# A change to a kernel

A Trainium2 kernel in raw Bass. Each change is traced through the code before it is run; then its result is given, and at the end why.

## The inputs

From the reference program:

~~~python
kernel_name = 'mk_prb_d2_jaxref_r8_cc28c2'
~~~

The reference program's inputs, by name, type and shape:

~~~text
L0_attn_x: float32 [4, 256, 256]
L0_attn_in_proj_w: float32 [1160, 256]
L0_attn_conv_w: float32 [640, 4]
L0_attn_conv_b: float32 [640]
L0_attn_dt_bias: float32 [8]
L0_attn_A_log: float32 [8]
L0_attn_D: float32 [8]
L0_attn_norm_w: float32 [512]
L0_attn_out_proj_w: float32 [256, 512]
L0_ffn_ln1_w: float32 [256]
L0_ffn_wq: float32 [256, 2048]
L0_ffn_wk: float32 [256, 512]
L0_ffn_wv: float32 [256, 512]
L0_ffn_wo: float32 [2048, 256]
L0_ffn_ln2_w: float32 [256]
L0_ffn_gate_w: float32 [256, 8]
L0_ffn_w1: float32 [8, 256, 1024]
L0_ffn_w2: float32 [8, 1024, 256]
L0_ffn_w3: float32 [8, 256, 1024]
L1_attn_in_proj_w: float32 [256, 1344]
L1_attn_conv_w: float32 [768, 4]
L1_attn_conv_b: float32 [768]
L1_attn_A_log: float32 [64]
L1_attn_D: float32 [64]
L1_attn_dt_bias: float32 [64]
L1_attn_norm_w: float32 [512]
L1_attn_out_proj_w: float32 [512, 256]
L1_ffn_gate_w: float32 [16, 256]
L1_ffn_w_gate: float32 [16, 176, 256]
L1_ffn_w_up: float32 [16, 176, 256]
L1_ffn_w_down: float32 [16, 256, 176]
~~~

## The kernel

This version passes the check below. Parts that the changes do not touch are left out, as marked.

~~~python
from contextlib import ExitStack
import numpy as np
import concourse.bass as bass
from concourse import mybir
from concourse.alu_op_type import AluOpType as ALU
F32 = mybir.dt.float32
F32R = mybir.dt.float32r
BF16 = mybir.dt.bfloat16
ACT = mybir.ActivationFunctionType
X = mybir.AxisListType.X
P = 128
B, S, H = 4, 256, 256
T = B * S
KH = H // P
HALF = 512
NHALF = T // HALF
TT = T // P
# ... lines 18 to 21 left out
NHQ, NKV, D = 32, 8, 64
QT = NHQ * D // P
KT = NKV * D // P
X0, F0, TOP0 = 8, 1024, 2
# ... lines 26 to 33 left out
def half(hf):
    return slice(hf * HALF, (hf + 1) * HALF)
# ... lines 36 to 40 left out
def wait_after(eng, sem, n):
    if not (isinstance(n, int) and n <= 0):
        eng.wait_ge(sem, n)
def product3(nc, out, w_hi, w_lo, x_hi, x_lo, start, stop):
    nc.tensor.matmul(out, w_hi, x_hi, start=start, stop=False)
    nc.tensor.matmul(out, w_hi, x_lo, start=False, stop=False)
    return nc.tensor.matmul(out, w_lo, x_hi, start=False, stop=stop)
def norm_phase(nc, new, name, src, dst, ones, eps, centred, weight=None, hi=None, lo=None, ready=None):
    n = src.shape[1]
    width = n * P
    with ExitStack() as ctx:
        sb, sem = new(ctx)
# ... lines 53 to 144 left out
def mixer_project(nc, new, name, w_dram, cw_dram, xn_hi, xn_lo, conv_outs, gate_s, dt, cp, dt_rows, tiles, mup, dcol, bias_col, da_dram,
# ... lines 146 to 149 left out
    with ExitStack() as ctx:
        sb, sem = new(ctx)
# ... lines 152 to 248 left out
def turn_phase(nc, new, name, conv_x, bt, dt, cp, DT, x_tok, b_tok, dt_tok, cp_tok, ident):
    n, nh = bt.shape[0], DT.stop - DT.start
    with ExitStack() as ctx:
        sb, sem = new(ctx)
# ... lines 253 to 284 left out
def scan0_phase(nc, new, conv_x, bt, ct, x_tok, b_tok, dt_tok, cp_tok, da_dram, delta_dram, d_col, gate_s, y_t, ident):
    with ExitStack() as ctx:
        sb, sem = new(ctx)
# ... lines 288 to 298 left out
        through = sb("through", [P, NH0, P0])
# ... lines 300 to 303 left out
        ps_o = ctx.enter_context(nc.psum_tensor("s0_o", [P, HALF], F32))
        ps_t = ctx.enter_context(nc.psum_tensor("s0_t", [P, 2, HALF], F32))
# ... lines 306 to 363 left out
        def _(dve):
            dve.wait_ge(ld_delta, 16)
            for b, first, last in turns(dve, B):
                for c in range(2):
# ... lines 368 to 375 left out
                    nc.vector.tensor_tensor(m[:, c], decay[:, c], ps_g[:, c, 0:Q0].unsqueeze(1).to_broadcast([P, NH0, Q0]),
                                            ALU.mult).then_inc(m_made, 1)
                    if c == 0:
                        dve.wait_ge(xd_made, 2 * b + 1)
                        nc.vector.tensor_tensor(xdec[:], xd[:, 0], decay[:, 0, :, Q0 - 1:Q0].to_broadcast([P, NH0, P0]),
                                                ALU.mult).then_inc(xdec_made, 1)
                dve.wait_ge(o_made, b + 1)
                nc.vector.tensor_tensor(through[:], ps_o[:].rearrange("p (h q) -> p h q", q=P0),
                                        cp_tok[:, bass.ds(2 * b + 1, 1), :].rearrange("p a h -> p (a h)").unsqueeze(2).to_broadcast([P, NH0, P0]),
                                        ALU.mult).then_inc(o_scaled, 1)
# ... lines 386 to 388 left out
                nc.vector.tensor_tensor(y_tok[:, 1], ps_y[:, 1], through[:].rearrange("p h q -> p (h q)"), ALU.add).then_inc(y_kept, 1)
# ... lines 390 to 396 left out
def router_phase(nc, new, name, h_t, gw, lower, w_dram, ident, X_, TOP, renorm):
    with ExitStack() as ctx:
        sb, sem = new(ctx)
# ... lines 400 to 408 left out
        ps_t = ctx.enter_context(nc.psum_tensor(name + "_ps_t", [P, NHALF, HALF], F32))
        logits, shifted, exped, weighed, turned, copied, sent, chain = (
            sem(s) for s in ("logits", "shifted", "exped", "weighed", "turned", "copied", "sent", "chain"))
# ... lines 412 to 424 left out
        def _(act):
# ... lines 426 to 428 left out
            nc.scalar.activation(w_t[:].rearrange("e (a t) -> e a t", a=NHALF), ps_t[0:X_], ACT.Copy).then_inc(copied, 1)
# ... lines 430 to 435 left out
        def _(dve):
# ... lines 437 to 446 left out
            nc.vector.tensor_tensor(d[:], l3, mx[:].unsqueeze(2).to_broadcast(wide), ALU.subtract).then_inc(shifted, 1)
# ... lines 448 to 464 left out
def split_phase(nc, new, src, hi, lo):
    with ExitStack() as ctx:
        sb, sem = new(ctx)
        his = sem("his")
        block = ctx.enter_context(nc.Block())
        @block.scalar
        def _(act):
            for hf in range(NHALF):
                nc.scalar.activation(hi[:, :, half(hf)], src[:, :, half(hf)], ACT.Copy).then_inc(his, 1)
# ... lines 474 to 478 left out
def mixer_out_phase(nc, new, name, y_t, w_dram, addends, dst):
    n = y_t.shape[1]
    with ExitStack() as ctx:
        sb, sem = new(ctx)
# ... lines 483 to 488 left out
        loaded, w_his, y_his, w_los, y_los, made, chain = (
            sem(s) for s in ("loaded", "w_his", "y_his", "w_los", "y_los", "made", "chain"))
# ... lines 491 to 495 left out
        def _(act):
            for hf in range(NHALF):
                nc.scalar.activation(y_hi[:, :, half(hf)], y_t[:, :, half(hf)], ACT.Copy).then_inc(y_his, 1)
                if hf == 0:
                    act.wait_ge(loaded, 16)
                    nc.scalar.activation(w_hi[:], w_raw[:], ACT.Copy).then_inc(w_his, 1)
        @block.gpsimd
        def _(pool):
            pool.wait_ge(w_his, 1)
            nc.gpsimd.tensor_tensor(w_lo[:], w_raw[:], w_hi[:].bitcast(F32), ALU.subtract).then_inc(w_los, 1)
# ... lines 506 to 517 left out
        def _(dve):
            for hf in range(NHALF):
                dve.wait_ge(y_his, hf + 1)
                nc.vector.tensor_tensor(y_lo[:, :, half(hf)], y_t[:, :, half(hf)], y_hi[:, :, half(hf)].bitcast(F32),
                                        ALU.subtract).then_inc(y_los, 1)
            done = 0
            for hf in range(NHALF):
                for m in range(KH):
                    dve.wait_ge(made, hf * KH + m + 1)
                    for i, a in enumerate(addends):
                        src = ps[:, m, hf] if i == 0 else dst[:, m, half(hf)]
                        nc.vector.tensor_tensor(dst[:, m, half(hf)], src, a[:, m, half(hf)], ALU.add).then_inc(chain, 1)
                        done += 1
                        dve.wait_ge(chain, done)
def keys_values_phase(nc, new, io, hn_hi, hn_lo, kz, v_tok):
    with ExitStack() as ctx:
        sb, sem = new(ctx)
# ... lines 535 to 538 left out
        loaded, w_his, w_los, made, low_took, high_took, v_took, zeroed = (
            sem(s) for s in ("loaded", "w_his", "w_los", "made", "low_took", "high_took", "v_took", "zeroed"))
# ... lines 541 to 543 left out
        def _(sp):
            sp.dma_start(w_raw[:, 0], io["wk"].rearrange("(k p) n -> p k n", p=P)).then_inc(loaded, 16)
            sp.dma_start(w_raw[:, 1], io["wv"].rearrange("(k p) n -> p k n", p=P)).then_inc(loaded, 16)
# ... lines 547 to 551 left out
        def _(pe):
            pe.wait_ge(w_los, 1)
            for n in range(nk + TT):
# ... lines 555 to 557 left out
                for k in range(KH):
                    if n < nk:
                        f = slice(n // 2 * P, (n // 2 + 1) * P)
                        mm = product3(nc, ps[:, n % 8], w_hi[:, 0, k, f], w_lo[:, 0, k, f],
                                      hn_hi[:, k, half(n % 2)], hn_lo[:, k, half(n % 2)], k == 0, k == KH - 1)
                    else:
                        tok = slice((n - nk) * P, (n - nk + 1) * P)
                        mm = product3(nc, ps[:, n % 8], hn_hi[:, k, tok], hn_lo[:, k, tok],
                                      w_hi[:, 1, k], w_lo[:, 1, k], k == 0, k == KH - 1)
                mm.then_inc(made, 1)
        @block.scalar
        def _(act):
            act.wait_ge(loaded, 32)
            nc.scalar.activation(w_hi[:], w_raw[:], ACT.Copy).then_inc(w_his, 1)
            for n in range(nk):
                act.wait_ge(made, n + 1)
                nc.scalar.activation(kz[0:D, 0, n // 2, half(n % 2)], ps[0:D, n % 8], ACT.Copy).then_inc(low_took, 1)
            for t in range(0, TT, 2):
                act.wait_ge(made, nk + t + 1)
                nc.scalar.activation(v_tok[:, t, :], ps[:, (nk + t) % 8], ACT.Copy).then_inc(v_took, 1)
        @block.vector
        def _(dve):
            dve.wait_ge(w_his, 1)
            nc.vector.tensor_tensor(w_lo[:], w_raw[:], w_hi[:].bitcast(F32), ALU.subtract).then_inc(w_los, 1)
            for n in range(nk):
                dve.wait_ge(made, n + 1)
                nc.vector.tensor_copy(kz[D:P, 1, n // 2, half(n % 2)], ps[D:P, n % 8]).then_inc(high_took, 1)
            for t in range(1, TT, 2):
                dve.wait_ge(made, nk + t + 1)
# ... lines 587 to 593 stand in the diff
        wq_hi, wo_hi = sb("wq_hi", [P, 2, KH, P], F32R), sb("wo_hi", [P, 2, H], F32R)
        wq_lo, wo_lo = sb("wq_lo", [P, 2, KH, P], F32R), sb("wo_lo", [P, 2, H], F32R)
        q = sb("q", [P, 2, T])
        vs = sb("vs", [P, TT, P])
        probs = sb("probs", [P, 2, 6 * P])
        pt_a = sb("pt_a", [P, 2, 2, 2 * P])
# ... lines 600 to 635 stand in the diff
                pool.wait_ge(wq_his, NI * m + i + 1)
                nc.gpsimd.tensor_tensor(wq_lo[:, i % 2], wq_raw[:, i % 2], wq_hi[:, i % 2].bitcast(F32), ALU.subtract).then_inc(wq_los, 1)
# ... lines 638 to 686 stand in the diff
                s0 = ps_s0[:, b % 2, 0:2 * P].rearrange("p (h k) -> p h k", h=2)
                kzm = kz[:, :, bass.ds(m, 1), :].rearrange("p h a t -> p h (a t)")
                nc.tensor.matmul(s1, q[:, i % 2, tok + P:tok + S], kzm[:, :, tok:tok + S], start=True, stop=False)
                nc.tensor.matmul(s1[:, :, P:], ident_bf, mask_bf.unsqueeze(1).to_broadcast(both), start=False, stop=True)
                nc.tensor.matmul(s0, q[:, i % 2, tok:tok + P], kzm[:, :, tok:tok + P], start=True, stop=False)
                nc.tensor.matmul(s0, ident_bf, mask_bf.unsqueeze(1).to_broadcast(both), start=False, stop=True).then_inc(s_made, 1)
            def turn(m, i, b):
                u = NU * m + 4 * i + b
                p = probs[:, b % 2]
                pe.wait_ge(p_made, u + 1)
                wait_after(pe, pta_copied, u)
                for h in range(2):
# ... lines 699 to 766 stand in the diff
                parts = ((ps_s1[:, b % 2, 0:2 * P], 0, 2 * P), (ps_s1[:, b % 2, 2 * P:4 * P], 2 * P, 2 * P),
                         (ps_s0[:, b % 2, 0:P], 4 * P, P), (ps_s0[:, b % 2, P:2 * P], 5 * P, P))
                for n, (src, c, w) in enumerate(parts):
                    op = nc.scalar.activation(probs[:, b % 2, c:c + w], src, ACT.Exp, bias=nb[:, b % 2, n:n + 1], scale=SCALE,
                                              accum_out=rs[:, b % 2, n:n + 1])
                op.then_inc(exp_made, 1)
            def take_pt(m, i, b):
# ... lines 774 to 808 stand in the diff
                nc.vector.reduce_max(mx[:, b % 2, 0:2], ps_s1[:, b % 2].rearrange("p (h k) -> p h k", h=2), axis=X)
# ... lines 810 to 859 stand in the diff
        self.nc, self.w_dram, self.func, self.t_hi, self.t_lo, self.acc = nc, w_dram, func, t_hi, t_lo, acc
        self.raw_ab, self.raw_c = sb("raw_ab", [P, 2, 2, H]), sb("raw_c", [P, 2, H])
        self.ab_hi, self.ab_lo = sb("ab_hi", [P, 2, 2, H], F32R), sb("ab_lo", [P, 2, 2, H], F32R)
        self.c_hi, self.c_lo = sb("c_hi", [P, 2, H], F32R), sb("c_lo", [P, 2, H], F32R)
        self.r, self.rc, self.g = sb("r", [P, 2, HALF]), sb("rc", [P, 2, HALF]), sb("g", [P, 2, HALF])
        self.g_hi, self.g_lo = sb("g_hi", [P, 2, HALF], F32R), sb("g_lo", [P, 2, HALF], F32R)
        self.ps_u = ctx.enter_context(nc.psum_tensor(name + "_u", [P, 2, HALF], F32))
        self.ps_v = ctx.enter_context(nc.psum_tensor(name + "_v", [P, 2, HALF], F32))
        self.ps_y = ctx.enter_context(nc.psum_tensor(name + "_y", [P, KH, HALF], F32))
        self.ld_ab, self.ld_c = [sem("ld_ab0"), sem("ld_ab1")], [sem("ld_c0"), sem("ld_c1")]
        (self.ab_his, self.ab_los, self.c_his, self.c_los, self.u_made, self.r_made, self.rc_made, self.g_made, self.g_his,
         self.g_los, self.y_made, self.y_added, self.cleared) = (
            sem(s) for s in ("ab_his", "ab_los", "c_his", "c_los", "u_made", "r_made", "rc_made", "g_made", "g_his", "g_los",
                             "y_made", "y_added", "cleared"))
    def load(self, sp, t, j):
        src = self.w_dram[bass.ds(2 * t + j, 1)].rearrange("a p j n -> p (a j) n")
        wait_after(sp, self.ab_los, 2 * t + j - 1)
        sp.dma_start(self.raw_ab[:, j], src[:, 0:2]).then_inc(self.ld_ab[j], 16)
        wait_after(sp, self.c_los, 2 * t + j - 1)
        sp.dma_start(self.raw_c[:, j], src[:, 2]).then_inc(self.ld_c[j], 16)
    def up(self, pe, t, s):
        nc, (hf, j), n = self.nc, divmod(s, 2), 4 * t + s
# ... lines 882 to 884 left out
        for ps, i in ((self.ps_u, 0), (self.ps_v, 1)):
            for k in range(KH):
                f = slice(k * P, (k + 1) * P)
                mm = product3(nc, ps[:, j], self.ab_hi[:, j, i, f], self.ab_lo[:, j, i, f],
                              self.t_hi[:, k, half(hf)], self.t_lo[:, k, half(hf)], k == 0, k == KH - 1)
        mm.then_inc(self.u_made, 1)
    def down(self, pe, t, s):
        nc, (hf, j), n = self.nc, divmod(s, 2), 4 * t + s
# ... lines 893 to 897 left out
        for d in range(KH):
            f = slice(d * P, (d + 1) * P)
# ... lines 900 to 911 left out
    def split_ab_hi(self, act, t, j):
        act.wait_ge(self.ld_ab[j], 16 * (t + 1))
        wait_after(act, self.u_made, 4 * t - 1 + j)
        self.nc.scalar.activation(self.ab_hi[:, j], self.raw_ab[:, j], ACT.Copy).then_inc(self.ab_his, 1)
    def split_c_hi(self, act, t, j):
        act.wait_ge(self.ld_c[j], 16 * (t + 1))
        wait_after(act, self.y_made, 4 * t - 1 + j)
        self.nc.scalar.activation(self.c_hi[:, j], self.raw_c[:, j], ACT.Copy).then_inc(self.c_his, 1)
    def act_step(self, act, t, s, first, last):
# ... lines 921 to 927 left out
        wait_after(act, self.rc_made, n - 1)
# ... lines 929 to 933 left out
        self.nc.scalar.activation(self.g_hi[:, j], self.g[:, j], ACT.Copy).then_inc(self.g_his, 1)
    def split_c_lo(self, pool, t, j):
        pool.wait_ge(self.c_his, 2 * t + j + 1)
        self.nc.gpsimd.tensor_tensor(self.c_lo[:, j], self.raw_c[:, j], self.c_hi[:, j].bitcast(F32),
                                     ALU.subtract).then_inc(self.c_los, 1)
    def pool_step(self, pool, t, s, router):
        (hf, j), n = divmod(s, 2), 4 * t + s
        pool.wait_ge(self.r_made, n + 1)
        self.nc.gpsimd.tensor_tensor(self.rc[:, j], self.r[:, j], router, ALU.mult).then_inc(self.rc_made, 1)
        if s < 2:
            self.split_c_lo(pool, t, s)
    def dve_start(self, dve):
        self.nc.vector.memset(self.acc[:], 0.0).then_inc(self.cleared, 1)
        dve.wait_ge(self.cleared, 1)
    def split_ab_lo(self, dve, t, j):
        dve.wait_ge(self.ab_his, 2 * t + j + 1)
        self.nc.vector.tensor_tensor(self.ab_lo[:, j], self.raw_ab[:, j], self.ab_hi[:, j].bitcast(F32),
                                     ALU.subtract).then_inc(self.ab_los, 1)
    def add_y(self, dve, t, hf):
        dve.wait_ge(self.y_made, 4 * t + 2 * hf + 2)
        op = self.nc.vector.tensor_tensor(self.acc[:, :, half(hf)], self.ps_y[:], self.acc[:, :, half(hf)], ALU.add)
        op.then_inc(self.y_added, 1)
    def dve_step(self, dve, t, s, first, last):
        nc, j, n = self.nc, s % 2, 4 * t + s
        if s == 0 and first:
            self.split_ab_lo(dve, t, 0)
            self.split_ab_lo(dve, t, 1)
        if s >= 2 and not last:
            self.split_ab_lo(dve, t + 1, s - 2)
        if s == 3:
            self.add_y(dve, t, 0)
        if s == 1 and not first:
            self.add_y(dve, t - 1, 1)
        dve.wait_ge(self.rc_made, n + 1)
        nc.vector.tensor_tensor(self.g[:, j], self.rc[:, j], self.ps_v[:, j], ALU.mult).then_inc(self.g_made, 1)
        dve.wait_ge(self.g_his, n + 1)
        nc.vector.tensor_tensor(self.g_lo[:, j], self.g[:, j], self.g_hi[:, j].bitcast(F32), ALU.subtract).then_inc(self.g_los, 1)
    def dve_end(self, dve, t):
        self.add_y(dve, t, 1)
def experts0_phase(nc, new, io, t_hi, t_lo, cw_dram, moe_t):
    NT = FT0 // 2
# ... lines 975 to 995 stand in the diff
        @block.tensor
        def _(pe):
            for e, first, last in turns(pe, X0):
                for t in range(NT):
                    for s in range(4):
                        x.pe_step(pe, NT * e + t, s, first and t == 0)
# ... lines 1002 to 1020 stand in the diff
            for e, first, last in turns(dve, X0):
                for t in range(NT):
                    for s in range(4):
                        x.dve_step(dve, NT * e + t, s, first and t == 0, last and t == NT - 1)
            x.dve_end(dve, NT * X0 - 1)
def router_segments(q):
    out, p = [], 0
    while p < P:
        e = (q * P + p) // F1
        stop = min(P, (e + 1) * F1 - q * P)
        out.append((e, p, stop))
        p = stop
    return out if len(out) > 1 else [(out[0][0], 0, P // 2), (out[0][0], P // 2, P)]
def experts1_phase(nc, new, io, t_hi, t_lo, cw_dram, moe_t):
    NT = FT1 // 2
    with ExitStack() as ctx:
        sb, sem = new(ctx)
        x = Experts(nc, ctx, new, "x1", io["x1_w"], ACT.Silu, t_hi, t_lo, moe_t)
        router = sb("router", [P, 2, T])
        ld_router = [sem("ld_router0"), sem("ld_router1")]
        nc.scalar.preload_act_table(ACT.Silu)
        block = ctx.enter_context(nc.Block())
        @block.sync
        def _(sp):
            for t in range(NT):
                for j in range(2):
                    x.load(sp, t, j)
                    if t > 0:
                        sp.wait_ge(x.rc_made, 4 * (t - 1) + 3 + j)
                    for e, a, z in router_segments(2 * t + j):
                        sp.dma_start(router[a:z, j], cw_dram[e:e + 1].partition_broadcast(z - a)).then_inc(ld_router[j], 16)
        @block.tensor
        def _(pe):
            for t, first, last in turns(pe, NT):
                for s in range(4):
                    x.pe_step(pe, t, s, first)
            x.pe_end(pe, NT - 1)
# ... lines 1058 to 1063 left out
        def _(pool):
            for t, first, last in turns(pool, NT):
                for s in range(4):
                    if s < 2:
                        pool.wait_ge(ld_router[s], 32 * (t + 1))
# ... lines 1069 to 1076 left out
def scan1_phase(nc, new, conv_x, bt, ct, x_tok, b_tok, dt_tok, cp_tok, da_dram, tot_dram, delta_dram, d_col, y_t, ident):
    with ExitStack() as ctx:
        sb, sem = new(ctx)
# ... lines 1080 to 1091 left out
        through = sb("through", [P, E1])
# ... lines 1093 to 1096 left out
        ps_o = ctx.enter_context(nc.psum_tensor("s1_o", [P, HALF], F32))
        ps_t = ctx.enter_context(nc.psum_tensor("s1_t", [P, HALF], F32))
        (tot_sent, ld_delta, ld_tot, ld_da, staged, g_made, scanned, m_made, xd_made, xbd_made, xdec_made, y_made, s_made, decayed,
         s_kept, o_made, o_scaled, y_kept, turned, y_out, cleared, state_clear) = (sem(s) for s in (
# ... lines 1101 to 1105 left out
        def _(sp):
            def load_decays(c):
                for b in range(B):
                    sp.dma_start(da[b * Q1:(b + 1) * Q1, :],
                                 da_dram[bass.ds(c * B + b, 1)].rearrange("c h l -> c (h l)").partition_broadcast(Q1)).then_inc(ld_da, 16)
# ... lines 1111 to 1114 left out
            sp.dma_start(tot[:].rearrange("p c n -> p (c n)"),
                         tot_dram.rearrange("(o c) h -> o (c h)", o=1).partition_broadcast(P)).then_inc(ld_tot, 16)
# ... lines 1117 to 1120 left out
        def _(pool):
            nc.gpsimd.memset(xbd[:], 0.0).then_inc(cleared, 1)
            nc.gpsimd.memset(state[:], 0.0).then_inc(state_clear, 1)
            for c, first, last in turns(pool, NC1):
                wait_after(pool, s_made, c)
                wait_after(pool, o_made, c)
# ... lines 1127 to 1129 left out
                nc.gpsimd.tensor_copy(bs[:], b_tok[:, bass.ds(c, 1), :].rearrange("p a n -> p (a n)")).then_inc(staged, 1)
                pool.wait_ge(o_made, c + 1)
                pool.wait_ge(ld_tot, 16)
                st = state[:].rearrange("n b (h q) -> n (b h) q", q=P1)
                nc.gpsimd.tensor_tensor(st, st, tot[:, bass.ds(c, 1), :].rearrange("p a n -> p (a n)").unsqueeze(2).to_broadcast([P, B * NH1, P1]),
                                        ALU.mult).then_inc(decayed, 1)
        @block.tensor
        def _(pe):
            for c, first, last in turns(pe, NC1):
                pe.wait_ge(staged, c + 1)
                for b in range(B):
                    rows = slice(b * Q1, (b + 1) * Q1)
# ... lines 1142 to 1145 left out
                for b in range(B):
                    rows = slice(b * Q1, (b + 1) * Q1)
                    mm = nc.tensor.matmul(ps_o[rows, :], cts[:, rows], state[:, b], start=True, stop=True, tile_position=(0, b * Q1))
                mm.then_inc(o_made, 1)
                pe.wait_ge(xdec_made, c + 1)
                for b in range(B):
                    rows = slice(b * Q1, (b + 1) * Q1)
                    mm = nc.tensor.matmul(ps_s[:, b], bs[rows, :], xdec[rows].rearrange("p h q -> p (h q)"), start=True, stop=True,
                                          tile_position=(b * Q1, 0))
                mm.then_inc(s_made, 1)
# ... lines 1156 to 1167 left out
        def _(act):
            act.wait_ge(cleared, 1)
            for c, first, last in turns(act, NC1):
                act.wait_ge(xd_made, c + 1)
                for b in range(B):
                    rows = slice(b * Q1, (b + 1) * Q1)
# ... lines 1174 to 1176 left out
        def _(dve):
            dve.wait_ge(ld_delta, 16)
            for c, first, last in turns(dve, NC1):
                dve.wait_ge(ld_da, 64 * (c + 1))
                nc.vector.tensor_tensor_scan(decay[:].rearrange("p h l -> p (h l)"), da[:], delta[:], 0.0,
                                             ALU.mult, ALU.add).then_inc(scanned, 1)
                nc.vector.tensor_tensor(xd[:], x_tok[:, bass.ds(c, 1), :].rearrange("p a (h q) -> p (a h) q", q=P1),
                                        dt_tok[:, bass.ds(c, 1), :].rearrange("p a h -> p (a h)").unsqueeze(2).to_broadcast([P, NH1, P1]),
                                        ALU.mult).then_inc(xd_made, 1)
                dve.wait_ge(xd_made, c + 1)
                dve.wait_ge(scanned, c + 1)
                nc.vector.tensor_tensor(xdec[:], xd[:], decay[:, :, Q1 - 1:Q1].to_broadcast([P, NH1, P1]),
                                        ALU.mult).then_inc(xdec_made, 1)
                dve.wait_ge(g_made, c + 1)
                nc.vector.tensor_tensor(m[:], decay[:], ps_g[:, 0:Q1].unsqueeze(1).to_broadcast([P, NH1, Q1]),
                                        ALU.mult).then_inc(m_made, 1)
                dve.wait_ge(o_made, c + 1)
                nc.vector.tensor_tensor(through[:].rearrange("p (h q) -> p h q", q=P1), ps_o[:].rearrange("p (h q) -> p h q", q=P1),
                                        cp_tok[:, bass.ds(c, 1), :].rearrange("p a h -> p (a h)").unsqueeze(2).to_broadcast([P, NH1, P1]),
                                        ALU.mult).then_inc(o_scaled, 1)
                dve.wait_ge(s_made, c + 1)
# ... lines 1198 to 1203 left out
                for hq in range(HQ):
                    for b in range(B):
                        rows, cols = slice(b * Q1, (b + 1) * Q1), slice(hq * P, (hq + 1) * P)
# ... lines 1207 to 1229 left out
def program(nc, io, out):
    count = [0]
    def new(ctx):
        count[0] += 1
        n = count[0]
        def sb(name, shape, dt=F32):
            return ctx.enter_context(nc.sbuf_tensor(f"t{n}_{name}", shape, dt))
        mine = []
        def sem(name):
            mine.append(nc.alloc_semaphore(f"s{n}_{name}"))
            return mine[-1]
# ... lines 1241 to 1246 left out
    with ExitStack() as whole:
        sb, sem = new(whole)
# ... lines 1249 to 1313 left out
        with ExitStack() as layer:
            sbl, _ = new(layer)
            attn_t = sbl("attn_t", [P, KH, T])
            with ExitStack() as att:
                sba, _ = new(att)
                hn = sba("hn", [P, KH, T])
                hn_hi, hn_lo = sba("hn_hi", [P, KH, T], F32R), sba("hn_lo", [P, KH, T], F32R)
                kz, v_tok = sba("kz", [P, 2, KT, T]), sba("v_tok", [P, TT, NKV * D])
# ... lines 1322 to 1405 left out
    a["wq_tiles"] = np.ascontiguousarray(wq.transpose(2, 1, 0, 3))
    a["wo_tiles"] = np.ascontiguousarray(g["L0_ffn_wo"].reshape(NHQ, D, H)[order].reshape(QT, P, H))
# ... lines 1408 to 1423 left out
def build(nc, arrays):
    io = {k: nc.dram_tensor(f"in_{k}", v.shape, mybir.dt.from_np(v.dtype), kind="ExternalInput").ap() for k, v in arrays.items()}
# ... lines 1426 to 1436 left out
~~~

## The check

Each version is built for the chip and then run in the instruction-level simulator with its race detector on. The run must end, and the outputs must be finite and agree with the reference within bounds. A version can fail by a data race, a semaphore race, a deadlock, NaN or inf, wrong values, a read of memory that it has not written, or a refusal by the build. The simulator fills memory that was never written with NaN and refuses most reads of bytes that still belong to an earlier tile.

## Change 1, to the kernel above

~~~diff
--- before.py
+++ after.py
@@ -587,7 +587,9 @@
                 nc.vector.tensor_copy(v_tok[:, t, :], ps[:, (nk + t) % 8])
 def attention_phase(nc, new, io, hn_hi, hn_lo, kz, v_tok, attn_t, ident, ident_bf, mask_bf):
     SCALE = float(D) ** -0.5
-    NI, NU = 4, 16
+    NI = NHQ // NKV
+    NU = NI * B
+    AHEAD = 2
     with ExitStack() as ctx:
         sb, sem = new(ctx)
         wq_raw, wo_raw = sb("wq_raw", [P, 2, KH, P]), sb("wo_raw", [P, 2, H])
@@ -600,36 +602,41 @@
         pt_b = sb("pt_b", [P, 2, 2, P])
         mx, nb = sb("mx", [P, 2, 4]), sb("nb", [P, 2, 4])
         rs, ri = sb("rs", [P, 2, 4]), sb("ri", [P, 2, 4])
-        o_t = sb("o_t", [P, 2, T])
         o_hi, o_lo = sb("o_hi", [P, 2, T], F32R), sb("o_lo", [P, 2, T], F32R)
-        ps_a = ctx.enter_context(nc.psum_tensor("at_a", [P, 2, HALF], F32))
+        ps_a = ctx.enter_context(nc.psum_tensor("at_a", [P, HALF], F32))
         ps_s1 = ctx.enter_context(nc.psum_tensor("at_s1", [P, 2, HALF], F32))
         ps_s0 = ctx.enter_context(nc.psum_tensor("at_s0", [P, 2, HALF], F32))
         ps_t = ctx.enter_context(nc.psum_tensor("at_t", [P, 2, HALF], F32))
+        ps_o = ctx.enter_context(nc.psum_tensor("at_o", [P, HALF], F32))
         ld_q, ld_o = [sem("ld_q0"), sem("ld_q1")], [sem("ld_o0"), sem("ld_o1")]
-        (wq_his, wq_los, wo_his, wo_los, q_made, q_low, q_high, v_staged, s_made, maxed, nb_made, exp_made,
-         inverted, p_made, ta_made, tb_made, pta_copied, ptb_copied, o_made, o_copied, o_his, o_los, wo_made, wo_taken,
-         cleared) = (
-            sem(s) for s in ("wq_his", "wq_los", "wo_his", "wo_los", "q_made", "q_low", "q_high", "v_staged",
-                             "s_made", "maxed", "nb_made", "exp_made", "inverted", "p_made", "ta_made", "tb_made",
-                             "pta_copied", "ptb_copied", "o_made", "o_copied", "o_his", "o_los", "wo_made", "wo_taken",
-                             "cleared"))
+        (wq_his, wq_los, wo_his, wo_los, q_made, q_taken, v_staged, s_made, maxed, nb_made, exp_made, inverted, p_made,
+         ta_made, tb_made, pta_copied, ptb_copied, o_made, o_his, o_los, wo_made, wo_taken, cleared) = (
+            sem(s) for s in ("wq_his", "wq_los", "wo_his", "wo_los", "q_made", "q_taken", "v_staged", "s_made", "maxed",
+                             "nb_made", "exp_made", "inverted", "p_made", "ta_made", "tb_made", "pta_copied",
+                             "ptb_copied", "o_made", "o_his", "o_los", "wo_made", "wo_taken", "cleared"))
         nc.scalar.preload_act_table(ACT.Exp)
         block = ctx.enter_context(nc.Block())
+        def later(m, i, b, n):
+            k = 4 * i + b + n
+            if k >= NU:
+                m, k = m + 1, k - NU
+            return None if isinstance(m, int) and m >= KT else (m, k // B, k % B)
+        def next_tile(m, i, n):
+            u = later(m, i, 0, n * B)
+            return u and u[:2]
         @block.sync
         def _(sp):
-            def load(j, i, wait):
-                if wait:
-                    wait_after(sp, wq_los, j - 1)
-                sp.dma_start(wq_raw[:, i % 2], io["wq_tiles"][bass.ds(j, 1)].rearrange("a p k n -> p (a k) n")).then_inc(ld_q[i % 2], 16)
-                if wait:
-                    wait_after(sp, wo_los, j - 1)
-                sp.dma_start(wo_raw[:, i % 2], io["wo_tiles"][bass.ds(j, 1)].rearrange("a p n -> p (a n)")).then_inc(ld_o[i % 2], 16)
+            def load(m, i):
+                j, slot = NI * m + i, i % 2
+                wait_after(sp, wq_los, j - 1)
+                sp.dma_start(wq_raw[:, slot], io["wq_tiles"][bass.ds(j, 1)].rearrange("a p k n -> p (a k) n")).then_inc(ld_q[slot], 16)
+                wait_after(sp, wo_los, j - 1)
+                sp.dma_start(wo_raw[:, slot], io["wo_tiles"][bass.ds(j, 1)].rearrange("a p n -> p (a n)")).then_inc(ld_o[slot], 16)
             for i in range(NI):
-                load(i, i, i >= 2)
+                load(0, i)
             with sp.Fori(1, KT) as m:
                 for i in range(NI):
-                    load(NI * m + i, i, True)
+                    load(m, i)
         @block.gpsimd
         def _(pool):
             def split_q(m, i):
@@ -638,49 +645,51 @@
             def split_o(m, i):
                 pool.wait_ge(wo_his, NI * m + i + 1)
                 nc.gpsimd.tensor_tensor(wo_lo[:, i % 2], wo_raw[:, i % 2], wo_hi[:, i % 2].bitcast(F32), ALU.subtract).then_inc(wo_los, 1)
-            def normalize(m, i, b):
-                u = NU * m + 4 * i + b
-                wait_after(pool, inverted, u + 1)
-                p = probs[:, b % 2]
-                p1 = p[:, 0:4 * P].rearrange("p (h k) -> p h k", h=2)
-                nc.gpsimd.tensor_tensor(p1, p1, ri[:, b % 2, 0:2].unsqueeze(2).to_broadcast([P, 2, 2 * P]), ALU.mult)
-                for n in (2, 3):
-                    p0 = p[:, (2 + n) * P:(3 + n) * P]
-                    op = nc.gpsimd.tensor_scalar(p0, p0, ri[:, b % 2, n:n + 1], None, ALU.mult)
-                op.then_inc(p_made, 1)
+            def stage_v(m, b):
+                wait_after(pool, o_made, NU * m - B + b + 1)
+                nc.gpsimd.tensor_copy(vs[:, 2 * b:2 * b + 2], v_tok[:, 2 * b:2 * b + 2, bass.ds(m * P, P)]).then_inc(v_staged, 1)
+            split_q(0, 0)
+            split_q(0, 1)
+            for b in range(B):
+                stage_v(0, b)
             for m, first, last in turns(pool, KT):
-                split_q(m, 0)
-                wait_after(pool, o_made, NU * m)
-                nc.gpsimd.tensor_copy(vs[:], v_tok[:, :, bass.ds(m * P, P)]).then_inc(v_staged, 1)
                 for i in range(NI):
-                    for b in range(B):
-                        normalize(m, i, b)
-                        if b == 0:
-                            if i + 1 < NI:
-                                split_q(m, i + 1)
-                            split_o(m, i)
+                    split_o(m, i)
+                    ahead = next_tile(m, i, 2)
+                    if ahead:
+                        split_q(*ahead)
+                    if i == NI - 1 and not last:
+                        for b in range(B):
+                            stage_v(m + 1, b)
         @block.tensor
         def _(pe):
-            def q_proj(m, i):
+            def project_q(m, i, hf):
                 j = NI * m + i
-                pe.wait_ge(wq_los, j + 1)
-                wait_after(pe, q_low, j)
-                wait_after(pe, q_high, j)
-                wait_after(pe, wo_taken, 4 * (NI * m + max(i - 1, 0)))
-                for hf in range(NHALF):
-                    for k in range(KH):
-                        mm = product3(nc, ps_a[:, hf], wq_hi[:, i % 2, k], wq_lo[:, i % 2, k],
-                                      hn_hi[:, k, half(hf)], hn_lo[:, k, half(hf)], k == 0, k == KH - 1)
-                    mm.then_inc(q_made, 1)
+                if hf == 0:
+                    pe.wait_ge(wq_los, j + 1)
+                wait_after(pe, q_taken, 2 * j + hf)
+                wait_after(pe, wo_taken, 4 * (j - 2) + 2 * (hf + 1))
+                for k in range(KH):
+                    mm = product3(nc, ps_a[:], wq_hi[:, i % 2, k], wq_lo[:, i % 2, k],
+                                  hn_hi[:, k, half(hf)], hn_lo[:, k, half(hf)], k == 0, k == KH - 1)
+                mm.then_inc(q_made, 1)
+            def project_o(m, i, hf, d, queries):
+                j = NI * m + i
+                if hf == 0 and d == 0:
+                    pe.wait_ge(wo_los, j + 1)
+                if d == 0:
+                    pe.wait_ge(o_los, 4 * j + 2 * hf + 2)
+                wait_after(pe, wo_taken, 4 * j + 2 * hf + d)
+                if d == 0 and queries:
+                    pe.wait_ge(q_taken, 2 * (j + 2) + (1 if hf else 0))
+                f = slice(d * P, (d + 1) * P)
+                product3(nc, ps_a[:], wo_hi[:, i % 2, f], wo_lo[:, i % 2, f],
+                         o_hi[:, i % 2, half(hf)], o_lo[:, i % 2, half(hf)], True, True).then_inc(wo_made, 1)
             def scores(m, i, b):
                 u = NU * m + 4 * i + b
-                if b == 0:
-                    pe.wait_ge(q_low, NI * m + i + 1)
-                    pe.wait_ge(q_high, NI * m + i + 1)
-                if i or b > 1:
-                    wait_after(pe, exp_made, u - 1)
-                else:
-                    wait_after(pe, exp_made, NU * m)
+                if b % 2 == 0:
+                    pe.wait_ge(q_taken, 2 * (NI * m + i) + b // 2 + 1)
+                wait_after(pe, exp_made, u - 1)
                 both = [P, 2, P]
                 tok = b * S
                 s1 = ps_s1[:, b % 2].rearrange("p (h k) -> p h k", h=2)
@@ -699,68 +708,64 @@
                     nc.tensor.transpose(ps_t[:, 0, 2 * h * P:(2 * h + 1) * P], p[:, (4 + h) * P:(5 + h) * P], ident)
                     mm = nc.tensor.transpose(ps_t[:, 0, (2 * h + 1) * P:(2 * h + 2) * P], p[:, 2 * h * P:(2 * h + 1) * P], ident)
                 mm.then_inc(ta_made, 1)
-                wait_after(pe, o_copied, u)
+                wait_after(pe, ptb_copied, u)
                 for h in range(2):
                     mm = nc.tensor.transpose(ps_t[:, 1, h * P:(h + 1) * P], p[:, (2 * h + 1) * P:(2 * h + 2) * P], ident)
                 mm.then_inc(tb_made, 1)
             def heads_out(m, i, b):
                 u = NU * m + 4 * i + b
+                if i == 0:
+                    pe.wait_ge(v_staged, B * m + b + 1)
                 pe.wait_ge(pta_copied, u + 1)
                 pe.wait_ge(ptb_copied, u + 1)
+                wait_after(pe, o_los, u)
                 for h in range(2):
                     rows = slice(h * D, (h + 1) * D)
-                    nc.tensor.matmul(ps_t[rows, 1, 2 * P:4 * P], vs[:, 2 * b, rows], pt_a[:, b % 2, h], start=True, stop=False)
-                    mm = nc.tensor.matmul(ps_t[rows, 1, 3 * P:4 * P], vs[:, 2 * b + 1, rows], pt_b[:, b % 2, h], start=False, stop=True)
+                    nc.tensor.matmul(ps_o[rows, 0:2 * P], vs[:, 2 * b, rows], pt_a[:, b % 2, h], start=True, stop=False)
+                    mm = nc.tensor.matmul(ps_o[rows, P:2 * P], vs[:, 2 * b + 1, rows], pt_b[:, b % 2, h], start=False, stop=True)
                 mm.then_inc(o_made, 1)
-            def project(m, i):
-                j = NI * m + i
-                pe.wait_ge(wo_los, j + 1)
-                pe.wait_ge(o_los, j + 1)
-                wait_after(pe, q_low, NI * m + min(i + 2, NI))
-                wait_after(pe, q_high, NI * m + min(i + 2, NI))
-                for n in range(4):
-                    d, hf = n // 2, n % 2
-                    wait_after(pe, wo_taken, 4 * j + max(n - 1, 0))
-                    f = slice(d * P, (d + 1) * P)
-                    product3(nc, ps_a[:, hf], wo_hi[:, i % 2, f], wo_lo[:, i % 2, f],
-                             o_hi[:, i % 2, half(hf)], o_lo[:, i % 2, half(hf)], True, True).then_inc(wo_made, 1)
+            for hf in range(NHALF):
+                project_q(0, 0, hf)
+            for b in range(AHEAD):
+                scores(0, 0, b)
             for m, first, last in turns(pe, KT):
-                q_proj(m, 0)
-                pe.wait_ge(v_staged, m + 1)
-                scores(m, 0, 0)
                 for i in range(NI):
                     for b in range(B):
-                        if b == 1 and i + 1 < NI:
-                            q_proj(m, i + 1)
-                        if b + 1 < B:
-                            scores(m, i, b + 1)
-                        elif i + 1 < NI:
-                            scores(m, i + 1, 0)
                         turn(m, i, b)
+                        following = next_tile(m, i, 1)
+                        if b % 2 == 0 and following:
+                            project_q(*following, b // 2)
+                        done = None
+                        if b == 1 and not (first and i == 0):
+                            done = ((m, i - 1) if i else (m - 1, NI - 1)) + (1,)
+                        if b == 3:
+                            done = (m, i, 0)
+                        if done:
+                            project_o(*done, 0, following)
+                        unit = later(m, i, b, AHEAD)
+                        if unit:
+                            scores(*unit)
+                        if done:
+                            project_o(*done, 1, following)
                         heads_out(m, i, b)
-                        if b == 0 and i > 0:
-                            project(m, i - 1)
-                project(m, NI - 1)
+            for d in range(KH):
+                project_o(KT - 1, NI - 1, 1, d, None)
         @block.scalar
         def _(act):
             def split_q(m, i):
                 j = NI * m + i
                 act.wait_ge(ld_q[i % 2], 16 * (NI // 2 * m + i // 2 + 1))
-                if i >= 2:
-                    wait_after(act, q_made, 2 * (j - 1))
+                wait_after(act, q_made, 2 * (j - 1))
                 nc.scalar.activation(wq_hi[:, i % 2], wq_raw[:, i % 2], ACT.Copy).then_inc(wq_his, 1)
             def split_o(m, i):
                 j = NI * m + i
                 act.wait_ge(ld_o[i % 2], 16 * (NI // 2 * m + i // 2 + 1))
-                if i >= 2:
-                    wait_after(act, wo_made, 4 * (j - 1))
-                else:
-                    wait_after(act, wo_made, 4 * NI * m)
+                wait_after(act, wo_made, 4 * (j - 1))
                 nc.scalar.activation(wo_hi[:, i % 2], wo_raw[:, i % 2], ACT.Copy).then_inc(wo_his, 1)
-            def take_q(m, i):
+            def take_q(m, i, hf):
                 j = NI * m + i
-                act.wait_ge(q_made, 2 * j + 2)
-                nc.scalar.activation(q[:, i % 2, half(1)], ps_a[:, 1], ACT.Copy).then_inc(q_high, 1)
+                act.wait_ge(q_made, 2 * j + hf + 1)
+                nc.scalar.activation(q[:, i % 2, half(hf)], ps_a[:], ACT.Copy).then_inc(q_taken, 1)
             def exps(m, i, b):
                 u = NU * m + 4 * i + b
                 wait_after(act, nb_made, u + 1)
@@ -774,35 +779,33 @@
                 u = NU * m + 4 * i + b
                 act.wait_ge(ta_made, u + 1)
                 nc.scalar.activation(pt_a[:, b % 2].rearrange("p h q -> p (h q)"), ps_t[:, 0], ACT.Copy).then_inc(pta_copied, 1)
-            def split_out(m, i):
-                act.wait_ge(o_copied, NU * m + 4 * (i + 1))
-                nc.scalar.activation(o_hi[:, i % 2], o_t[:, i % 2], ACT.Copy).then_inc(o_his, 1)
+            def take_o(m, i, b):
+                u = NU * m + 4 * i + b
+                act.wait_ge(o_made, u + 1)
+                nc.scalar.activation(o_hi[:, i % 2, b * S:(b + 1) * S], ps_o[:, 0:2 * P], ACT.Copy).then_inc(o_his, 1)
+            split_q(0, 0)
+            split_q(0, 1)
+            for hf in range(NHALF):
+                take_q(0, 0, hf)
+            for b in range(AHEAD):
+                exps(0, 0, b)
             for m, first, last in turns(act, KT):
-                split_q(m, 0)
-                take_q(m, 0)
-                exps(m, 0, 0)
                 for i in range(NI):
                     for b in range(B):
-                        if b == 0:
-                            if i + 1 < NI:
-                                split_q(m, i + 1)
+                        take_pt(m, i, b)
+                        following, ahead = next_tile(m, i, 1), next_tile(m, i, 2)
+                        if b % 2 == 0 and following:
+                            take_q(*following, b // 2)
+                        if b == 1 and ahead:
+                            split_q(*ahead)
+                        if b == 1:
                             split_o(m, i)
-                        if b == 1 and i + 1 < NI:
-                            take_q(m, i + 1)
-                        if b + 1 < B:
-                            exps(m, i, b + 1)
-                        elif i + 1 < NI:
-                            exps(m, i + 1, 0)
-                        if b == 0 and i > 0:
-                            split_out(m, i - 1)
-                        take_pt(m, i, b)
-                split_out(m, NI - 1)
+                        unit = later(m, i, b, AHEAD)
+                        if unit:
+                            exps(*unit)
+                        take_o(m, i, b)
         @block.vector
         def _(dve):
-            def take_q(m, i):
-                j = NI * m + i
-                dve.wait_ge(q_made, 2 * j + 1)
-                nc.vector.tensor_copy(q[:, i % 2, half(0)], ps_a[:, 0]).then_inc(q_low, 1)
             def maxima(m, i, b):
                 u = NU * m + 4 * i + b
                 dve.wait_ge(s_made, u + 1)
@@ -810,50 +813,49 @@
                 nc.vector.reduce_max(mx[:, b % 2, 2:4], ps_s0[:, b % 2, 0:2 * P].rearrange("p (h k) -> p h k", h=2), axis=X).then_inc(maxed, 1)
                 dve.wait_ge(maxed, u + 1)
                 nc.vector.tensor_scalar(nb[:, b % 2], mx[:, b % 2], -SCALE, None, ALU.mult).then_inc(nb_made, 1)
-            def invert(m, i, b):
+            def normalize(m, i, b):
                 u = NU * m + 4 * i + b
                 dve.wait_ge(exp_made, u + 1)
                 nc.vector.reciprocal(ri[:, b % 2], rs[:, b % 2]).then_inc(inverted, 1)
+                dve.wait_ge(inverted, u + 1)
+                for n, (c, w) in enumerate(((0, 2 * P), (2 * P, 2 * P), (4 * P, P), (5 * P, P))):
+                    p = probs[:, b % 2, c:c + w]
+                    op = nc.vector.tensor_scalar(p, p, ri[:, b % 2, n:n + 1], None, ALU.mult)
+                op.then_inc(p_made, 1)
             def take_pt(m, i, b):
                 u = NU * m + 4 * i + b
                 dve.wait_ge(tb_made, u + 1)
                 nc.vector.tensor_copy(pt_b[:, b % 2].rearrange("p h q -> p (h q)"), ps_t[:, 1, 0:2 * P]).then_inc(ptb_copied, 1)
-            def take_o(m, i, b):
+            def split_o(m, i, b):
                 u = NU * m + 4 * i + b
-                dve.wait_ge(o_made, u + 1)
-                nc.vector.tensor_copy(o_t[:, i % 2, b * S:(b + 1) * S], ps_t[:, 1, 2 * P:4 * P]).then_inc(o_copied, 1)
-            def split_out(m, i):
-                dve.wait_ge(o_his, NI * m + i + 1)
-                nc.vector.tensor_tensor(o_lo[:, i % 2], o_t[:, i % 2], o_hi[:, i % 2].bitcast(F32), ALU.subtract).then_inc(o_los, 1)
-            def take_projection(m, i):
+                dve.wait_ge(o_his, u + 1)
+                o = (slice(None), i % 2, slice(b * S, (b + 1) * S))
+                nc.vector.tensor_tensor(o_lo[o], ps_o[:, 0:2 * P], o_hi[o].bitcast(F32), ALU.subtract).then_inc(o_los, 1)
+            def take_projection(m, i, hf):
                 j = NI * m + i
-                for n in range(4):
-                    d, hf = n // 2, n % 2
-                    dve.wait_ge(wo_made, 4 * j + n + 1)
-                    nc.vector.tensor_tensor(attn_t[:, d, half(hf)], ps_a[:, hf], attn_t[:, d, half(hf)], ALU.add).then_inc(wo_taken, 1)
+                for d in range(KH):
+                    dve.wait_ge(wo_made, 4 * j + 2 * hf + d + 1)
+                    nc.vector.tensor_tensor(attn_t[:, d, half(hf)], ps_a[:],
+                                            attn_t[:, d, half(hf)], ALU.add).then_inc(wo_taken, 1)
             nc.vector.memset(attn_t[:], 0.0).then_inc(cleared, 1)
             dve.wait_ge(cleared, 1)
+            for b in range(AHEAD):
+                maxima(0, 0, b)
+                normalize(0, 0, b)
             for m, first, last in turns(dve, KT):
-                take_q(m, 0)
-                maxima(m, 0, 0)
-                invert(m, 0, 0)
                 for i in range(NI):
                     for b in range(B):
-                        last = i + 1 == NI and b + 1 == B
-                        ni, nb_ = (i, b + 1) if b + 1 < B else (i + 1, 0)
-                        if b == 1 and i + 1 < NI:
-                            take_q(m, i + 1)
-                        if not last:
-                            maxima(m, ni, nb_)
                         take_pt(m, i, b)
-                        if not last:
-                            invert(m, ni, nb_)
-                        take_o(m, i, b)
-                        if b == 0 and i > 0:
-                            split_out(m, i - 1)
-                            take_projection(m, i - 1)
-                split_out(m, NI - 1)
-                take_projection(m, NI - 1)
+                        if b == 1 and not (first and i == 0):
+                            take_projection(*((m, i - 1) if i else (m - 1, NI - 1)), 1)
+                        if b == 3:
+                            take_projection(m, i, 0)
+                        unit = later(m, i, b, AHEAD)
+                        if unit:
+                            maxima(*unit)
+                            normalize(*unit)
+                        split_o(m, i, b)
+            take_projection(KT - 1, NI - 1, 1)
 class Experts:
     def __init__(self, nc, ctx, new, name, w_dram, func, t_hi, t_lo, acc):
         sb, sem = new(ctx)
@@ -975,21 +977,17 @@
     with ExitStack() as ctx:
         sb, sem = new(ctx)
         x = Experts(nc, ctx, new, "x0", io["x0_w"], ACT.Relu, t_hi, t_lo, moe_t)
-        router = sb("router", [P, X0, T])
-        ld_router = sem("ld_router")
+        router = sb("router", [P, T])
+        ld_router = [sem("ld_router0"), sem("ld_router1")]
         block = ctx.enter_context(nc.Block())
         @block.sync
         def _(sp):
             for j in range(2):
                 x.load(sp, 0, j)
-            sp.dma_start(router[:, 0], cw_dram[0:1].partition_broadcast(P)).then_inc(ld_router, 16)
             for t in range(1, NT):
                 for j in range(2):
                     x.load(sp, t, j)
             with sp.Fori(1, X0) as e:
-                sp.wait_ge(ld_router, 16 * e)
-                sp.dma_start(router[:, bass.ds(e, 1)].rearrange("p a t -> p (a t)"),
-                             cw_dram[bass.ds(e, 1)].partition_broadcast(P)).then_inc(ld_router, 16)
                 for t in range(NT):
                     for j in range(2):
                         x.load(sp, NT * e + t, j)
@@ -1002,19 +1000,25 @@
             x.pe_end(pe, NT * X0 - 1)
         @block.scalar
         def _(act):
+            def load_router(e, hf):
+                act.dma_start(router[:, half(hf)], cw_dram[bass.ds(e, 1), half(hf)].partition_broadcast(P)).then_inc(ld_router[hf], 16)
+            for hf in range(NHALF):
+                load_router(0, hf)
             for e, first, last in turns(act, X0):
                 for t in range(NT):
                     for s in range(4):
                         x.act_step(act, NT * e + t, s, first and t == 0, last and t == NT - 1)
+                        if t == NT - 1 and s % 2 and not last:
+                            act.wait_ge(x.rc_made, 4 * NT * e + 4 * t + s + 1)
+                            load_router(e + 1, s // 2)
         @block.gpsimd
         def _(pool):
             for e, first, last in turns(pool, X0):
                 for t in range(NT):
                     for s in range(4):
-                        if t == 0 and s == 0:
-                            pool.wait_ge(ld_router, 16 * (e + 1))
-                        x.pool_step(pool, NT * e + t, s,
-                                    router[:, bass.ds(e, 1), half(s // 2)].rearrange("p a t -> p (a t)"))
+                        if t == 0 and s % 2 == 0:
+                            pool.wait_ge(ld_router[s // 2], 16 * (e + 1))
+                        x.pool_step(pool, NT * e + t, s, router[:, half(s // 2)])
         @block.vector
         def _(dve):
             x.dve_start(dve)
~~~

### Trace

1. The diff, hunk by hunk.
- Constants: NI=32/8=4, NU=16, AHEAD=2; KT=4, B=4, S=256.
- Allocations: `o_t` removed; `ps_a` shrinks to one bank; new `ps_o` of one bank; `q_low`, `q_high`, `o_copied` removed, `q_taken` added; helpers `later`, `next_tile`.
- SP: `load(m, i)` always goes through `wait_after`.
- Pool: `normalize` removed; `stage_v` per batch; `split_q` two tiles ahead.
- PE: `project_q` and `project_o` share `ps_a`; `heads_out` writes `ps_o`; `turn` waits on `ptb_copied`; new loop order.
- ACT: `take_q` per half; `take_o` reads `ps_o`; new order.
- DVE: `normalize` moves here; `split_o` reads `ps_o`; `take_projection` per half.
- experts0: `router` is `[P, T]`, loaded per half from ACT on `ld_router[hf]`.

2. Space and operands. PSUM banks: 1+2+2+2+1=8, the full set. SBUF shrinks. `o_lo` has one PSUM input, as does the `attn_t` add. Pool touches SBUF only. `turns` is left out, so whether m is a register when `later` forms m+1 cannot be seen.

3. `ps_a` order, with j the tile 0..15. PE writes per tile: b=0 Q(j+1,0); b=1 O(j-1,1,0), O(j-1,1,1); b=2 Q(j+1,1); b=3 O(j,0,0), O(j,0,1). Is each write behind the previous reader?
- Q(J,0), J=j+1: `wo_taken` ≥ 4(J-2)+2 = 4(j-1)+2, which counts O(j-1,0,1). For j=1 that is 2. Closed.
- Q(J,1): ≥ 4(j-1)+4 = 4j, which counts O(j-1,1,1). For j=0 it is skipped and `q_taken` ≥ 3 covers Q(1,0).
- O(j',1,0): `q_taken` ≥ 2(j'+2)+1; at j'=0 that is 5, the take of Q(2,0). Right.
- O(j,0,0): ≥ 2j+4, the take of Q(j+1,1), number 2(j+1)+2. Right.
- d=1 waits `wo_taken` ≥ 4j+2hf+1.
- Tile 15: `following` is None, no Q is issued, and the waits 58, 59, 60, 61, 62, 63 chain on `wo_taken`. Q(15,1) was taken before O(14,0,0).
The bank has one user at a time.

4. `q[:, i % 2, half(hf)]`. `take_q(j+1, hf)` overwrites tile j-1. It waits on `q_made` of a matmul issued in tile j. The scores of tile j-1 were all issued by (j-1, b=1). The Trainium skill, "TensorE: Matmul & The Clock Gate", states that matmuls start and end in program order, so that wait covers them. On the read side, `scores` waits 2j+b//2+1, the half holding tokens b·256.

5. Liveness over the first trips. ACT's prologue does `split_q(0,0)`, `split_q(0,1)` with waits of -2 and 0 skipped, then the takes and exps 0 and 1. At (0,1) ACT's `split_q(0,2)` needs `q_made` ≥ 2 and load 2, which needs `wq_los` ≥ 1. SP then stalls on `wo_los` ≥ 1; ACT's `split_o(0,0)` follows with `ld_o[0]` already at 16, and Pool's first loop item supplies it. At j=1, load 3 follows that release. `split_o(j)` waits `wo_made` ≥ 4(j-1), made in tile j-1 at b=1. PE at (j,1) needs `o_los` ≥ 4j, which DVE gives at (j-1,3). DVE at b=1 takes both projections before `maxima(u+2)`, and PE issues O d=0, `scores`, O d=1; `scores(u+2)` needs `exp_made` ≥ u+1, long met. At b=3 O(j,0,0) needs `wo_los` ≥ j+1: Pool's `split_o(j)` comes after `split_q(j+1)`, fed in tile j-1. No cycle appears.

6. `vs`. `stage_v(m+1, b)` waits `o_made` ≥ 16(m+1)-4+b+1 = 13+b for m=0, the completion of unit 12+b, the last reader of those slots. PE waits `v_staged` ≥ 4m+b+1. Pool reaches the staging after `split_q(m+1, 1)`, fed at (3,1), and nothing in units 12 to 15 needs a later Pool item.

7. `probs`, `rs`, `ri`, scores banks. `exps(u+2)` overwrites `probs[:, b % 2]`, read by both transpose groups of `turn(u)`. Of the two groups' own counts, ACT has waited only `ta_made` ≥ u+1 directly. The wait `nb_made` ≥ u+3 comes from DVE's `maxima(u+2)`, issued after DVE's `take_pt(u)` waited `tb_made` ≥ u+1, and also after `s_made` of `scores(u+2)`, which follows `turn(u)` on PE. Closed twice. `rs` slot reuse: reciprocal(u) was waited by `inverted`. `ri`, read by `normalize(u)`, is rewritten at u+2 after waits that descend from `p_made` ≥ u+1. `nb` slot: DVE waited `exp_made` ≥ u+2 in `normalize(u+1)`. `scores(u)` waits `exp_made` ≥ u-1, unit u-2 of the same bank, whose exps followed the maxima. The four multiplies write disjoint columns.

8. `ps_t`, `pt_a`, `pt_b`. Bank 0 is rewritten after `pta_copied` ≥ u, bank 1 after `ptb_copied` ≥ u; each bank has a single reader. `pt_a` slot of u-2 is read by `heads_out(u-2)`, ahead of `turn(u)` on PE.

9. `ps_o`. Two engines read the same bank: could they collide? The Trainium skill, "PSUM — Partial Sum Buffer", counts read against read as a collision. DVE's `split_o` waits `o_his` ≥ u+1, the completion of ACT's read. PE's next write waits `o_los` ≥ u, which covers both. Accumulation: h=0 writes partitions 0..63 with `start=True`, h=1 writes 64..127, separate quadrants; the second matmul adds on columns 128..255, bits set. Both contract over all 128 rows, so no row tiles differ.

10. `o_hi`, `o_lo` reuse. Unit (j,b) overwrites tile j-2. Half 0 was read at (j-2,3), half 1 at (j-1,1), both before `heads_out(u)` on PE, whose `o_made` gates the writers. O(j,hf) waits `o_los` ≥ 4j+2hf+2, both batches of the half. `wo_hi` slot: `wo_made` ≥ 4(j-1) counts all four products of j-2. `wq_hi`: `q_made` ≥ 2(j-1) covers tile j-2. `attn_t`: the same region is updated one tile later, ordered through `wo_taken` then `wo_made`.

11. Router. The reload of half s//2 waits `rc_made` ≥ 4(NT·e+t)+s+1 for s=1 and 3, the last Pool read of that half in expert e. Earlier reads are counted too. `pool_step` n needs `r_made` ≥ n+1; lines 921 to 933 of `act_step` are partly left out, and DVE's wait on `g_his` n+1 places step n's copy after `rc_made` n+1. Pool waits 16(e+1) per half. Semaphore race? The next increment of `ld_router[hf]` follows an `rc_made` value posted after Pool's wait for the former load, so each semaphore has one DMA in flight. Half 1 of expert 0 is waited at s=2.

12. Weighing. No printed line leaves an access unordered, and no wait count disagrees with its producer. The riskiest new accesses are the shared `ps_a` bank, closed by `pe.wait_ge(q_taken, 2 * (j + 2) + (1 if hf else 0))` with the `wo_taken` waits, and the double read of `ps_o`, closed by `dve.wait_ge(o_his, u + 1)`. Remaining doubt lies in the register arithmetic inside `turns`, which is left out. The forecast is a pass.

Verdict before the run: it passes the check (chance of passing: 72 in 100).

### Result

The version passed the check.

## Why change 1 passed

A near version failed with a data race:

~~~text
PsumBankConflict: PSUM bank conflict (core 0): Activation READ(at_t) and the earlier PE WRITE(at_t) both use PSUM bank 7, partitions 0-31, and nothing orders them: the earlier instruction is PE instruction #498 and engine Activation is only synchronized with PE instructions through #492.
Prior Instruction I-1836 :  PE Matmult out=[dt.float32@at_t_set+640:[[1024, 128], [1, 128]]] in=[dt.float32@t1_ident_set:[[128, 128], [1, 128]], dt.float32@t14_probs_set+1152:[[1536, 128], [1, 128]]] start_tensor_calc=True stop_tensor_calc=True is_transpose=True tile_size=(128, 128) tile_position=(0, 0)  update:S[s14_tb_made]++1
[cut]
~~~

From that version to this one (the hunks that bear on the fault; 3 others are left out):

~~~diff
--- before.py
+++ after.py
@@ -604,8 +604,9 @@
         rs, ri = sb("rs", [P, 2, 4]), sb("ri", [P, 2, 4])
         o_hi, o_lo = sb("o_hi", [P, 2, T], F32R), sb("o_lo", [P, 2, T], F32R)
-        ps_a = ctx.enter_context(nc.psum_tensor("at_a", [P, 2, HALF], F32))
+        ps_a = ctx.enter_context(nc.psum_tensor("at_a", [P, HALF], F32))
         ps_s1 = ctx.enter_context(nc.psum_tensor("at_s1", [P, 2, HALF], F32))
         ps_s0 = ctx.enter_context(nc.psum_tensor("at_s0", [P, 2, HALF], F32))
         ps_t = ctx.enter_context(nc.psum_tensor("at_t", [P, 2, HALF], F32))
+        ps_o = ctx.enter_context(nc.psum_tensor("at_o", [P, HALF], F32))
         ld_q, ld_o = [sem("ld_q0"), sem("ld_q1")], [sem("ld_o0"), sem("ld_o1")]
         (wq_his, wq_los, wo_his, wo_los, q_made, q_taken, v_staged, s_made, maxed, nb_made, exp_made, inverted, p_made,
@@ -721,6 +722,6 @@
                 for h in range(2):
                     rows = slice(h * D, (h + 1) * D)
-                    nc.tensor.matmul(ps_t[rows, 1, 2 * P:4 * P], vs[:, 2 * b, rows], pt_a[:, b % 2, h], start=True, stop=False)
-                    mm = nc.tensor.matmul(ps_t[rows, 1, 3 * P:4 * P], vs[:, 2 * b + 1, rows], pt_b[:, b % 2, h], start=False, stop=True)
+                    nc.tensor.matmul(ps_o[rows, 0:2 * P], vs[:, 2 * b, rows], pt_a[:, b % 2, h], start=True, stop=False)
+                    mm = nc.tensor.matmul(ps_o[rows, P:2 * P], vs[:, 2 * b + 1, rows], pt_b[:, b % 2, h], start=False, stop=True)
                 mm.then_inc(o_made, 1)
             for hf in range(NHALF):
@@ -776,5 +783,5 @@
                 u = NU * m + 4 * i + b
                 act.wait_ge(o_made, u + 1)
-                nc.scalar.activation(o_hi[:, i % 2, b * S:(b + 1) * S], ps_t[:, 1, 2 * P:4 * P], ACT.Copy).then_inc(o_his, 1)
+                nc.scalar.activation(o_hi[:, i % 2, b * S:(b + 1) * S], ps_o[:, 0:2 * P], ACT.Copy).then_inc(o_his, 1)
             split_q(0, 0)
             split_q(0, 1)
@@ -824,10 +831,10 @@
                 dve.wait_ge(o_his, u + 1)
                 o = (slice(None), i % 2, slice(b * S, (b + 1) * S))
-                nc.vector.tensor_tensor(o_lo[o], ps_t[:, 1, 2 * P:4 * P], o_hi[o].bitcast(F32), ALU.subtract).then_inc(o_los, 1)
+                nc.vector.tensor_tensor(o_lo[o], ps_o[:, 0:2 * P], o_hi[o].bitcast(F32), ALU.subtract).then_inc(o_los, 1)
             def take_projection(m, i, hf):
                 j = NI * m + i
                 for d in range(KH):
                     dve.wait_ge(wo_made, 4 * j + 2 * hf + d + 1)
-                    nc.vector.tensor_tensor(attn_t[:, d, half(hf)], ps_a[:, d if hf == 0 else 1 - d],
+                    nc.vector.tensor_tensor(attn_t[:, d, half(hf)], ps_a[:],
                                             attn_t[:, d, half(hf)], ALU.add).then_inc(wo_taken, 1)
             nc.vector.memset(attn_t[:], 0.0).then_inc(cleared, 1)
~~~

The tightest place is the second bank of `ps_t`. The original kernel kept both the `tb_made` transposes and the `heads_out` result there. `wait_after(pe, o_copied, u)` held the next transposes until that result had been read. The change replaces this wait with `ptb_copied`, which covers DVE's `take_pt` but not the later read of the same unit's result. That is enough only because the result moved to `ps_o`, a bank freed by shrinking `ps_a`.

The near version left the result in `ps_t[:, 1, 2 * P:4 * P]`. The write in its message, I-1836, lies at 640 = 512+128, the h=1 transpose. It reads `probs` at 1152 = 768+384, slot 1, so an odd unit. The ACT instruction is cut from the message; ACT's only printed read of that bank is `take_o`, which waits on `o_made` alone, and the gap from #492 to #498 matches the six transposes of `turn`, which points to `take_o` of the unit before. The columns differ, but both lie in bank 7.

The Trainium skill, "PSUM — Partial Sum Buffer", gives the rule: two engines on one bank and quadrant collide even at disjoint columns. The message agrees with it.

In `ps_o`, `dve.wait_ge(o_his, u + 1)` puts DVE's read behind ACT's, and `wait_after(pe, o_los, u)` puts the next write behind both. Behaviour on the chip: not run.

The trace in hindsight. Steps 8 and 9 decided it: each `ps_t` bank has one reader, and `ps_o` is chained through `o_his` and `o_los`. The trace did not say that dropping `o_copied` depends on this move.

The counts in steps 3, 5, 6 and 10 hold on recount, including 58 to 63 and 13+b.

Step 11 is false in "DVE's wait on `g_his` n+1 places step n's copy after `rc_made` n+1". That wait follows the copy. The order must come through `g_made`, posted after `dve.wait_ge(self.rc_made, n + 1)`, and ACT's side of it is left out.

Steps 2 and 12 rested on the unseen `turns`. The pass settles that doubt for the build and the simulator.

To carry over. When a wait before a TensorE write into PSUM is replaced, list every access by another engine, read or write, to that bank and its quadrants, at any columns, and check that the new wait or another wait or barrier before the write covers each one or that the access has moved to another bank or quadrant.
